# A change to a kernel

A Trainium2 kernel in raw Bass. Each change is traced through the code before it is run; then its result is given, and at the end why.

## The kernel

This version passes the check below.

~~~python
from contextlib import ExitStack
import concourse.bass as bass
from concourse import mybir
ALU = mybir.AluOpType
ACT = mybir.ActivationFunctionType
AX_X = mybir.AxisListType.X
F32 = mybir.dt.float32
F32R = mybir.dt.float32r
U32 = mybir.dt.uint32
P = 128
LORA_SCALING = 32.0 / 16
def cond_resid_kernel(
    nc: bass.Bass,
    x: bass.AP,
    cond: bass.AP,
    w_base: bass.AP,
    b_base: bass.AP,
    lora_a: bass.AP,
    lora_b: bass.AP,
    skill_gate: bass.AP,
    skill_up: bass.AP,
    skill_down: bass.AP,
    shared_gate: bass.AP,
    shared_up: bass.AP,
    shared_down: bass.AP,
    w_l2: bass.AP,
    mask_l2: bass.AP,
    bias_l2: bass.AP,
    w_l3: bass.AP,
    mask_l3: bass.AP,
    bias_l3: bass.AP,
    out: bass.AP,
):
    B, T, D = x.shape
    E = cond.shape[1]
    R = lora_a.shape[1]
    I = skill_gate.shape[2]
    assert D == P and E * R == P and T == 4 * P and B == 2
    NT = T // P
    NC = I // P
    UNITS = [(b, k) for b in range(B) for k in range(3)]
    STEPS = len(UNITS) * NC
    SLOTS = 3
    H_SLOTS = 4
    LAG = 3
    HALF = STEPS // B
    NSETS = 1 + 2 * B
    def weight_set(b, k):
        return 0 if k == 0 else 2 * b + k
    ctx = ExitStack()
    with ctx:
        def sb(name, shape, dt=F32):
            return ctx.enter_context(nc.sbuf_tensor(name, shape, dt))
        def sem(name):
            return ctx.enter_context(nc.semaphore(name))
        ident = sb("ident", [P, P])
        ones = sb("ones", [P, P])
        tiny = sb("tiny", [P, 3])
        x_nat = sb("x_nat", [P, B, NT, D])
        xT = sb("xT", [P, B, T])
        a_sb = sb("a_sb", [P, D])
        b_nat = sb("b_nat", [P, E, R])
        wbase_sb = sb("wbase_sb", [P, D])
        wbaseT = sb("wbaseT", [P, P])
        bT_w = sb("bT_w", [P, B, P])
        w0_eff = sb("w0_eff", [P, B, P])
        bias0 = sb("bias0", [P, 1])
        cond_col = sb("cond_col", [P, B])
        cond_row = sb("cond_row", [P, B, E])
        own_group = sb("own_group", [P, 1, E])
        cond_own = sb("cond_own", [P, B, E])
        top_val = sb("top_val", [P, B, 8])
        top_idx = sb("top_idx", [P, B, 8], U32)
        top_dif = sb("top_dif", [P, B, 8])
        top_exp = sb("top_exp", [P, B, 8])
        z_sum = sb("z_sum", [P, B, 1])
        z_inv = sb("z_inv", [P, B, 1])
        probs = sb("probs", [P, B, 2])
        pair_sum = sb("pair_sum", [P, B, 1])
        pair_inv = sb("pair_inv", [P, B, 1])
        route_w = sb("route_w", [P, B, 2])
        x1 = sb("x1", [P, B, T])
        x1_hi = sb("x1_hi", [P, B, T], F32R)
        x1_lo = sb("x1_lo", [P, B, T], F32R)
        w_raw = sb("w_raw", [P, NSETS, 3, I])
        w_hi = sb("w_hi", [P, NSETS, 3, I], F32R)
        w_lo = sb("w_lo", [P, NSETS, 3, I], F32R)
        gelu_g = sb("gelu_g", [P, SLOTS, T])
        h = sb("h", [P, H_SLOTS, T])
        h_hi = sb("h_hi", [P, H_SLOTS, T], F32R)
        h_lo = sb("h_lo", [P, H_SLOTS, T], F32R)
        gw = sb("gw", [P, 2, E, P])
        mask_nat = sb("mask_nat", [P, 2, P])
        wsum = sb("wsum", [P, 2, B, P])
        wmask = sb("wmask", [P, 2, B, P])
        wres = sb("wres", [P, 2, B, P])
        a3T = sb("a3T", [P, B, P])
        w23 = sb("w23", [P, B, P])
        bias2 = sb("bias2", [P, 1])
        bias2_b = sb("bias2_b", [P, P])
        bias3_b = sb("bias3_b", [P, P])
        bias23 = sb("bias23", [P, B, P])
        x2T = sb("x2T", [P, B, T])
        out_sb = sb("out_sb", [P, B, NT, D])
        def bank(name):
            return ctx.enter_context(nc.psum_tensor(name, [P, T], F32))
        gate_ps = [bank(f"gate_ps{i}") for i in range(SLOTS)]
        up_ps = [bank(f"up_ps{i}") for i in range(SLOTS)]
        acc_ps = [bank(f"acc_ps{b}") for b in range(B)]
        xT_ps = [[gate_ps[0], up_ps[2]], [acc_ps[1], acc_ps[1]]]
        bT_ps = gate_ps[1]
        wbaseT_ps = gate_ps[2]
        w0_ps = [up_ps[0], up_ps[1]]
        x1_ps = acc_ps
        fold_ps = acc_ps[0]
        tail_ps = [gate_ps[0], up_ps[0]]
        x_in = [sem(f"x_in{b}") for b in range(B)]
        condrow_in = sem("condrow_in")
        lora_a_in = sem("lora_a_in")
        lora_b_in = sem("lora_b_in")
        wbase_in = sem("wbase_in")
        bias0_in = sem("bias0_in")
        w_in = [[sem(f"w_in{s}_{m}") for m in range(3)] for s in range(NSETS)]
        gw_in = sem("gw_in")
        mask_in = sem("mask_in")
        bias23_in = sem("bias23_in")
        out_done = sem("out_done")
        tiny_ready = sem("tiny_ready")
        ident_ready = sem("ident_ready")
        ones_ready = sem("ones_ready")
        xT_ps_ready = sem("xT_ps_ready")
        xT_ready = sem("xT_ready")
        bT_ps_ready = sem("bT_ps_ready")
        bT_w_ready = sem("bT_w_ready")
        w0_ps_ready = sem("w0_ps_ready")
        w0_ready = sem("w0_ready")
        x1_ps_ready = sem("x1_ps_ready")
        x1_hi_ready = sem("x1_hi_ready")
        x1_ready = sem("x1_ready")
        x1_lo_ready = sem("x1_lo_ready")
        topk_step = sem("topk_step")
        top_exp_ready = sem("top_exp_ready")
        route_step = sem("route_step")
        w_hi_ready = sem("w_hi_ready")
        w_lo_ready = sem("w_lo_ready")
        gate_ready = sem("gate_ready")
        up_ready = sem("up_ready")
        gelu_done = sem("gelu_done")
        h_ready = sem("h_ready")
        h_hi_ready = sem("h_hi_ready")
        h_lo_by_dve = sem("h_lo_by_dve")
        h_lo_by_pool = sem("h_lo_by_pool")
        down_done = sem("down_done")
        select_step = sem("select_step")
        wbaseT_ps_ready = sem("wbaseT_ps_ready")
        wbaseT_ready = sem("wbaseT_ready")
        wsum_step = sem("wsum_step")
        wmask_ready = sem("wmask_ready")
        wres_ready = sem("wres_ready")
        bias2_b_ready = sem("bias2_b_ready")
        a3_ps_ready = sem("a3_ps_ready")
        a3_ready = sem("a3_ready")
        w23_ps_ready = sem("w23_ps_ready")
        w23_ready = sem("w23_ready")
        x2_ready = sem("x2_ready")
        out_ps_ready = sem("out_ps_ready")
        out_ready = sem("out_ready")
        SPLIT_AT = {3 * n + m: (ws, m) for n, ws in enumerate(range(1, NSETS)) for m in range(3)}
        ROW1_AT = 5
        FOLD_AT = 20
        SUMS_AT = {s: 2 for s in range(3, 13)} | {s: 3 for s in range(13, 17)}
        POOL_LO = (13, 15)
        def h_lo_made(s):
            if s in POOL_LO:
                return h_lo_by_pool, POOL_LO.index(s) + 1
            return h_lo_by_dve, s + 1 - sum(n < s for n in POOL_LO)
        CHAINS = 2 * B
        block = ctx.enter_context(nc.Block())
        @block.sync
        def _(sp):
            x_v = x.rearrange("b (p n) d -> b p n d", n=NT)
            sp.dma_start(x_nat[:, 0], x_v[0]).then_inc(x_in[0], 16)
            sp.dma_start(cond_row[:].rearrange("p b e -> p (b e)"),
                         cond.rearrange("b e -> (b e)").partition_broadcast(P)).then_inc(condrow_in, 16)
            sp.dma_start(a_sb[:], lora_a.rearrange("e r c -> (e r) c")).then_inc(lora_a_in, 16)
            sp.dma_start(w_raw[:, 0, 0], shared_gate).then_inc(w_in[0][0], 16)
            sp.dma_start(w_raw[:, 0, 1], shared_up).then_inc(w_in[0][1], 16)
            sp.dma_start(bias0[:], b_base.rearrange("(p a) -> p a", a=1)).then_inc(bias0_in, 16)
            sp.dma_start(w_raw[:, 0, 2].rearrange("p (c d) -> p c d", c=NC),
                         shared_down.rearrange("(c p) d -> p c d", p=P)).then_inc(w_in[0][2], 16)
            sp.dma_start(x_nat[:, 1], x_v[1]).then_inc(x_in[1], 16)
            def fetch_experts(b):
                for k in range(2):
                    e = sp.value_load(top_idx[0:1, b, k:k + 1], min_val=0, max_val=E - 1)
                    s = weight_set(b, k + 1)
                    sp.dma_start(w_raw[:, s, 0], skill_gate[bass.ds(e, 1)].rearrange("a h i -> (a h) i")) \
                        .then_inc(w_in[s][0], 16)
                    sp.dma_start(w_raw[:, s, 1], skill_up[bass.ds(e, 1)].rearrange("a h i -> (a h) i")) \
                        .then_inc(w_in[s][1], 16)
                    sp.dma_start(w_raw[:, s, 2].rearrange("p (c d) -> p c d", c=NC),
                                 skill_down[bass.ds(e, 1)].rearrange("a (c p) d -> p (a c) d", p=P)) \
                        .then_inc(w_in[s][2], 16)
            sp.wait_ge(topk_step, 2 * B)
            fetch_experts(0)
            for layer, (w, m) in enumerate([(w_l2, mask_l2), (w_l3, mask_l3)]):
                sp.dma_start(mask_nat[:, layer], m).then_inc(mask_in, 16)
                sp.dma_start(gw[:, layer], w.rearrange("g o t -> o g t")).then_inc(gw_in, 16)
            sp.dma_start(bias2[:], bias_l2.rearrange("(p a) -> p a", a=1)).then_inc(bias23_in, 16)
            sp.dma_start(bias3_b[:], bias_l3.partition_broadcast(P)).then_inc(bias23_in, 16)
            fetch_experts(1)
            out_v = out.rearrange("b (p n) d -> b p n d", n=NT)
            sp.wait_ge(out_ready, 1)
            sp.dma_start(out_v[0], out_sb[:, 0]).then_inc(out_done, 16)
            for half in range(2):
                sp.wait_ge(out_ready, 2 + half)
                ns = slice(half * NT // 2, (half + 1) * NT // 2)
                sp.dma_start(out_v[1][:, ns], out_sb[:, 1, ns]).then_inc(out_done, 16)
            sp.wait_ge(out_done, 48)
        @block.gpsimd
        def _(pool):
            nc.gpsimd.memset(tiny[:], 0.0).then_inc(tiny_ready, 1)
            nc.gpsimd.memset(ident[:], 0.0).then_inc(ident_ready, 1)
            pool.wait_ge(ident_ready, 1)
            nc.gpsimd.affine_select(out=ident[:], in_=ident[:], compare_op=ALU.not_equal, fill=1.0, base=0,
                                    pattern=[[-1, P]], channel_multiplier=1).then_inc(ident_ready, 1)
            nc.gpsimd.memset(ones[:], 1.0).then_inc(ones_ready, 1)
            def split_lo(ws, m):
                pool.wait_ge(w_in[ws][m], 16)
                pool.wait_ge(w_hi_ready, 3 * ws + m + 1)
                nc.gpsimd.tensor_tensor(w_lo[:, ws, m], w_raw[:, ws, m], w_hi[:, ws, m].bitcast(F32),
                                        ALU.subtract).then_inc(w_lo_ready, 1)
            for m in range(3):
                split_lo(0, m)
            for s in range(STEPS):
                if s in SPLIT_AT:
                    split_lo(*SPLIT_AT[s])
                if s in POOL_LO:
                    i = s % H_SLOTS
                    pool.wait_ge(h_ready, s + 1)
                    pool.wait_ge(h_hi_ready, s + 1)
                    pool.wait_ge(down_done, s - H_SLOTS + 1)
                    nc.gpsimd.tensor_tensor(h_lo[:, i], h[:, i], h_hi[:, i].bitcast(F32), ALU.subtract) \
                        .then_inc(h_lo_by_pool, 1)
            pool.wait_ge(bias23_in, 32)
            pool.wait_ge(ones_ready, 1)
            nc.gpsimd.tensor_scalar(bias2_b[:], ones[:], bias2[:, 0:1], 1.0, ALU.mult, ALU.mult) \
                .then_inc(bias2_b_ready, 1)
            pool.wait_ge(wsum_step, CHAINS * E)
            pool.wait_ge(ident_ready, 2)
            pool.wait_ge(mask_in, 32)
            for layer in (1, 0):
                for b in range(B):
                    nc.gpsimd.tensor_tensor(wmask[:, layer, b], wsum[:, layer, b], mask_nat[:, layer], ALU.mult) \
                        .then_inc(wmask_ready, 1)
            for n, layer in enumerate((1, 0)):
                for b in range(B):
                    pool.wait_ge(wmask_ready, B * n + b + 1)
                    nc.gpsimd.tensor_tensor(wres[:, layer, b], wmask[:, layer, b], ident[:], ALU.add) \
                        .then_inc(wres_ready, 1)
        @block.scalar
        def _(act):
            act.dma_start(b_nat[:], lora_b.rearrange("e o r -> o e r")).then_inc(lora_b_in, 16)
            act.dma_start(wbase_sb[:], w_base).then_inc(wbase_in, 16)
            act.wait_ge(tiny_ready, 1)
            nc.scalar.activation(tiny[:, 1:2], tiny[:, 0:1], ACT.Exp)
            act.wait_ge(xT_ps_ready, 1)
            nc.scalar.activation(xT[:, 0, 0:T // 2], xT_ps[0][0][:, 0:T // 2], ACT.Copy).then_inc(xT_ready, 1)
            def x1_upper(b):
                act.wait_ge(bias0_in, 16)
                act.wait_ge(x1_ps_ready, b + 1)
                nc.scalar.activation(x1_hi[:, b], x1_ps[b][:], ACT.Identity, bias=bias0[:, 0:1]) \
                    .then_inc(x1_hi_ready, 1)
            def w_split(s, m):
                act.wait_ge(w_in[s][m], 16)
                nc.scalar.activation(w_hi[:, s, m], w_raw[:, s, m], ACT.Copy).then_inc(w_hi_ready, 1)
            w_split(0, 0)
            w_split(0, 1)
            x1_upper(0)
            act.wait_ge(topk_step, 2 * B + 1)
            nc.scalar.activation(top_exp[:], top_dif[:], ACT.Exp).then_inc(top_exp_ready, 1)
            nc.scalar.activation(tiny[:, 2:3], tiny[:, 0:1], ACT.Gelu_apprx_tanh)
            w_split(0, 2)
            def h_upper(s):
                act.wait_ge(h_ready, s + 1)
                if s >= H_SLOTS:
                    act.wait_ge(down_done, s - H_SLOTS + 1)
                nc.scalar.activation(h_hi[:, s % H_SLOTS], h[:, s % H_SLOTS], ACT.Copy).then_inc(h_hi_ready, 1)
            for s in range(STEPS + 1):
                if s < STEPS:
                    act.wait_ge(gate_ready, s + 1)
                    if s >= SLOTS:
                        act.wait_ge(h_ready, s - SLOTS + 1)
                    nc.scalar.activation(gelu_g[:, s % SLOTS], gate_ps[s % SLOTS][:], ACT.Gelu_apprx_tanh) \
                        .then_inc(gelu_done, 1)
                if s >= 1:
                    h_upper(s - 1)
                if s in SPLIT_AT:
                    w_split(*SPLIT_AT[s])
                if s == ROW1_AT + 1:
                    act.wait_ge(xT_ps_ready, 2)
                    nc.scalar.activation(xT[:, 1], xT_ps[1][0][:], ACT.Copy).then_inc(xT_ready, 1)
                if s == ROW1_AT + 4:
                    x1_upper(1)
                if s == FOLD_AT:
                    act.wait_ge(a3_ps_ready, 1)
                    nc.scalar.activation(a3T[:].rearrange("p b t -> p (b t)"), fold_ps[:, 0:B * P], ACT.Copy) \
                        .then_inc(a3_ready, 1)
        @block.vector
        def _(dve):
            dve.wait_ge(ident_ready, 2)
            nc.vector.reduce_sum(own_group[:], ident[:].rearrange("p (a g o) -> p a g o", a=1, o=R), AX_X) \
                .then_inc(select_step, 1)
            dve.wait_ge(condrow_in, 16)
            dve.wait_ge(select_step, 1)
            nc.vector.tensor_tensor(cond_own[:], cond_row[:], own_group[:].to_broadcast([P, B, E]), ALU.mult) \
                .then_inc(select_step, 1)
            nc.vector.max(top_val[:, 0], cond_row[:, 0]).then_inc(topk_step, 1)
            dve.wait_ge(select_step, 2)
            nc.vector.reduce_sum(cond_col[:], cond_own[:], AX_X).then_inc(select_step, 1)
            nc.vector.max(top_val[:, 1], cond_row[:, 1]).then_inc(topk_step, 1)
            dve.wait_ge(topk_step, B)
            nc.vector.max_index(top_idx[:, 0], top_val[:, 0], cond_row[:, 0]).then_inc(topk_step, 1)
            dve.wait_ge(select_step, 3)
            dve.wait_ge(bT_ps_ready, 1)
            def weight_lora(b):
                nc.vector.tensor_scalar(bT_w[:, b], bT_ps[:, 0:P], cond_col[:, b:b + 1], LORA_SCALING,
                                        ALU.mult, ALU.mult).then_inc(bT_w_ready, 1)
            def layer0_weight(b):
                dve.wait_ge(w0_ps_ready, b + 1)
                nc.vector.tensor_tensor(w0_eff[:, b], w0_ps[b][:, 0:P], wbaseT[:], ALU.add).then_inc(w0_ready, 1)
            weight_lora(0)
            nc.vector.max_index(top_idx[:, 1], top_val[:, 1], cond_row[:, 1]).then_inc(topk_step, 1)
            dve.wait_ge(xT_ps_ready, 1)
            nc.vector.tensor_copy(xT[:, 0, T // 2:T], xT_ps[0][1][:, T // 2:T]).then_inc(xT_ready, 1)
            dve.wait_ge(wbaseT_ps_ready, 1)
            nc.vector.tensor_tensor(wbaseT[:], wbaseT_ps[:, 0:P], ident[:], ALU.add).then_inc(wbaseT_ready, 1)
            dve.wait_ge(wbaseT_ready, 1)
            layer0_weight(0)
            weight_lora(1)
            nc.vector.tensor_tensor(top_dif[:], top_val[:], top_val[:, :, 0:1].to_broadcast([P, B, 8]),
                                    ALU.subtract).then_inc(topk_step, 1)
            layer0_weight(1)
            def x1_lower(b):
                dve.wait_ge(x1_hi_ready, b + 1)
                nc.vector.tensor_scalar(x1[:, b], x1_ps[b][:], bias0[:, 0:1], None, ALU.add).then_inc(x1_ready, 1)
                dve.wait_ge(x1_ready, b + 1)
                nc.vector.tensor_tensor(x1_lo[:, b], x1[:, b], x1_hi[:, b].bitcast(F32), ALU.subtract) \
                    .then_inc(x1_lo_ready, 1)
            dve.wait_ge(bias0_in, 16)
            x1_lower(0)
            def routing_weights():
                done = [0]
                def route(instruction):
                    done[0] += 1
                    instruction.then_inc(route_step, 1)
                    dve.wait_ge(route_step, done[0])
                dve.wait_ge(top_exp_ready, 1)
                route(nc.vector.reduce_sum(z_sum[:], top_exp[:], AX_X))
                route(nc.vector.reciprocal(z_inv[:], z_sum[:]))
                route(nc.vector.tensor_tensor(probs[:], top_exp[:, :, 0:2], z_inv[:].to_broadcast([P, B, 2]), ALU.mult))
                route(nc.vector.reduce_sum(pair_sum[:], probs[:], AX_X))
                route(nc.vector.reciprocal(pair_inv[:], pair_sum[:]))
                route(nc.vector.tensor_tensor(route_w[:], probs[:], pair_inv[:].to_broadcast([P, B, 2]), ALU.mult))
            assert sum(SUMS_AT.values()) == CHAINS * E
            def group_sums(first, count):
                for n in range(first, first + count):
                    g, layer, b = n // CHAINS, n % CHAINS // B, n % B
                    scalar = cond_row[:, b, g:g + 1]
                    dve.wait_ge(gw_in, 32)
                    if g == 0:
                        nc.vector.tensor_scalar(wsum[:, layer, b], gw[:, layer, g], scalar, None, ALU.mult) \
                            .then_inc(wsum_step, 1)
                    else:
                        dve.wait_ge(wsum_step, n - CHAINS + 1)
                        nc.vector.scalar_tensor_tensor(wsum[:, layer, b], gw[:, layer, g], scalar, wsum[:, layer, b],
                                                       ALU.mult, ALU.add).then_inc(wsum_step, 1)
            def h_product(s):
                b, k = UNITS[s // NC]
                i, j = s % SLOTS, s % H_SLOTS
                dve.wait_ge(up_ready, s + 1)
                dve.wait_ge(gelu_done, s + 1)
                if s >= H_SLOTS:
                    dve.wait_ge(h_hi_ready, s - H_SLOTS + 1)
                    dve.wait_ge(*h_lo_made(s - H_SLOTS))
                if k == 0:
                    nc.vector.tensor_tensor(h[:, j], up_ps[i][:], gelu_g[:, i], ALU.mult).then_inc(h_ready, 1)
                else:
                    nc.vector.scalar_tensor_tensor(h[:, j], up_ps[i][:], route_w[:, b, k - 1:k], gelu_g[:, i],
                                                   ALU.mult, ALU.mult).then_inc(h_ready, 1)
            def h_lower(s):
                i = s % H_SLOTS
                dve.wait_ge(h_ready, s + 1)
                dve.wait_ge(h_hi_ready, s + 1)
                if s >= H_SLOTS:
                    dve.wait_ge(down_done, s - H_SLOTS + 1)
                nc.vector.tensor_tensor(h_lo[:, i], h[:, i], h_hi[:, i].bitcast(F32), ALU.subtract) \
                    .then_inc(h_lo_by_dve, 1)
            def add_bias_out(b, bank, n0, n1):
                m = n1 - n0
                nc.vector.tensor_tensor(out_sb[:, b, n0:n1], bank[:, 0:m * P].rearrange("p (n o) -> p n o", n=m),
                                        bias23[:, b:b + 1].to_broadcast([P, m, P]), ALU.add).then_inc(out_ready, 1)
            for s in range(STEPS + 1):
                if s < STEPS:
                    h_product(s)
                if s >= 1 and s - 1 not in POOL_LO:
                    h_lower(s - 1)
                if s == 2:
                    routing_weights()
                if s == ROW1_AT + 4:
                    x1_lower(1)
                if s in SUMS_AT:
                    group_sums(sum(n for t, n in SUMS_AT.items() if t < s), SUMS_AT[s])
                if s == HALF + 3:
                    dve.wait_ge(down_done, HALF)
                    nc.vector.tensor_tensor(x2T[:, 0], acc_ps[0][:], x1[:, 0], ALU.add).then_inc(x2_ready, 1)
                if s == FOLD_AT + 3:
                    dve.wait_ge(w23_ps_ready, 1)
                    nc.vector.tensor_copy(w23[:].rearrange("p b o -> p (b o)"), fold_ps[:, 0:B * P]) \
                        .then_inc(w23_ready, 1)
                    dve.wait_ge(bias23_in, 32)
                    for b in range(B):
                        nc.vector.tensor_tensor(bias23[:, b], fold_ps[:, (B + b) * P:(B + b + 1) * P], bias3_b[:],
                                                ALU.add).then_inc(w23_ready, 1)
            dve.wait_ge(out_ps_ready, 1)
            dve.wait_ge(w23_ready, 1 + B)
            add_bias_out(0, acc_ps[0], 0, NT)
            dve.wait_ge(down_done, STEPS)
            for half in range(2):
                ts = slice(half * T // 2, (half + 1) * T // 2)
                nc.vector.tensor_tensor(x2T[:, 1, ts], acc_ps[1][:, ts], x1[:, 1, ts], ALU.add).then_inc(x2_ready, 1)
            for half in range(2):
                dve.wait_ge(out_ps_ready, 2 + half)
                add_bias_out(1, tail_ps[half], half * NT // 2, (half + 1) * NT // 2)
        @block.tensor
        def _(pe):
            mm = nc.tensor.matmul
            pe.wait_ge(ident_ready, 2)
            def keep_busy(times):
                for _ in range(times):
                    nc.tensor.transpose(xT_ps[1][0][:, 0:P], ident[:], ident[:])
            keep_busy(9)
            def transpose_x(b, ns):
                pe.wait_ge(x_in[b], 16)
                for n in ns:
                    last = nc.tensor.transpose(xT_ps[b][2 * n // NT][:, n * P:(n + 1) * P], x_nat[:, b, n], ident[:])
                if n == NT - 1:
                    last.then_inc(xT_ps_ready, 1)
            def layer0(b):
                pe.wait_ge(w0_ready, b + 1)
                pe.wait_ge(xT_ready, b + 2)
                mm(x1_ps[b][:], w0_eff[:, b], xT[:, b], start=True, stop=True).then_inc(x1_ps_ready, 1)
            transpose_x(0, range(0, NT // 2))
            pe.wait_ge(lora_b_in, 16)
            nc.tensor.transpose(bT_ps[:, 0:P], b_nat[:].rearrange("p e r -> p (e r)"), ident[:]) \
                .then_inc(bT_ps_ready, 1)
            transpose_x(0, range(NT // 2, NT))
            def lora(b):
                pe.wait_ge(bT_w_ready, b + 1)
                mm(w0_ps[b][:, 0:P], a_sb[:], bT_w[:, b], start=True, stop=True).then_inc(w0_ps_ready, 1)
            pe.wait_ge(wbase_in, 16)
            nc.tensor.transpose(wbaseT_ps[:, 0:P], wbase_sb[:], ident[:]).then_inc(wbaseT_ps_ready, 1)
            pe.wait_ge(lora_a_in, 16)
            keep_busy(2)
            lora(0)
            keep_busy(3)
            layer0(0)
            lora(1)
            def product(s, m, part):
                b, k = UNITS[s // NC]
                ws, c = weight_set(b, k), s % NC
                cols = slice(c * P, (c + 1) * P)
                ps = (gate_ps, up_ps)[m][s % SLOTS]
                if part == 0:
                    if s >= SLOTS:
                        pe.wait_ge((gelu_done, h_ready)[m], s - SLOTS + 1)
                    pe.wait_ge(w_hi_ready, 3 * ws + m + 1)
                    pe.wait_ge(x1_hi_ready, b + 1)
                    mm(ps[:], w_hi[:, ws, m, cols], x1_hi[:, b], start=True, stop=False)
                elif part == 1:
                    pe.wait_ge(w_lo_ready, 3 * ws + m + 1)
                    mm(ps[:], w_lo[:, ws, m, cols], x1_hi[:, b], start=False, stop=False)
                else:
                    pe.wait_ge(x1_lo_ready, b + 1)
                    mm(ps[:], w_hi[:, ws, m, cols], x1_lo[:, b], start=False, stop=True) \
                        .then_inc((gate_ready, up_ready)[m], 1)
            def down(s):
                b, k = UNITS[s // NC]
                ws, c, i = weight_set(b, k), s % NC, s % H_SLOTS
                cols = slice(c * P, (c + 1) * P)
                first, final = s % HALF == 0, s % HALF == HALF - 1
                pe.wait_ge(w_lo_ready, 3 * ws + 3)
                pe.wait_ge(h_hi_ready, s + 1)
                mm(acc_ps[b][:], w_hi[:, ws, 2, cols], h_hi[:, i], start=first, stop=False)
                mm(acc_ps[b][:], w_lo[:, ws, 2, cols], h_hi[:, i], start=False, stop=False)
                pe.wait_ge(*h_lo_made(s))
                mm(acc_ps[b][:], w_hi[:, ws, 2, cols], h_lo[:, i], start=False, stop=final).then_inc(down_done, 1)
            def output(b, bank, ns):
                for j, n in enumerate(ns):
                    last = mm(bank[:, j * P:(j + 1) * P], x2T[:, b, n * P:(n + 1) * P], w23[:, b],
                              start=True, stop=True)
                last.then_inc(out_ps_ready, 1)
            pe.wait_ge(w0_ready, B)
            for s in range(SLOTS):
                for m in range(2):
                    product(s, m, 0)
            for s in range(SLOTS):
                for m in range(2):
                    for part in (1, 2):
                        product(s, m, part)
            pe.wait_ge(x1_ready, 1)
            for s in range(SLOTS, STEPS + LAG):
                if s < STEPS:
                    for m in range(2):
                        for part in range(3):
                            product(s, m, part)
                if s == ROW1_AT:
                    transpose_x(1, range(NT))
                if s == ROW1_AT + 3:
                    layer0(1)
                if s == FOLD_AT - 1:
                    pe.wait_ge(x2_ready, 1)
                    pe.wait_ge(wres_ready, B)
                    for b in range(B):
                        last = nc.tensor.transpose(fold_ps[:, b * P:(b + 1) * P], wres[:, 1, b], ident[:])
                    last.then_inc(a3_ps_ready, 1)
                if s == FOLD_AT + 2:
                    pe.wait_ge(a3_ready, 1)
                    pe.wait_ge(wres_ready, 2 * B)
                    pe.wait_ge(bias2_b_ready, 1)
                    for b in range(B):
                        mm(fold_ps[:, b * P:(b + 1) * P], wres[:, 0, b], a3T[:, b], start=True, stop=True)
                        last = mm(fold_ps[:, (B + b) * P:(B + b + 1) * P], bias2_b[:], a3T[:, b],
                                  start=True, stop=True)
                    last.then_inc(w23_ps_ready, 1)
                if s == HALF + LAG:
                    pe.wait_ge(x1_ready, 2)
                if s == STEPS + LAG - 1:
                    pe.wait_ge(w23_ready, 1 + B)
                    output(0, acc_ps[0], range(NT))
                down(s - LAG)
            for half in range(2):
                pe.wait_ge(x2_ready, 2 + half)
                output(1, tail_ps[half], range(half * NT // 2, (half + 1) * NT // 2))
_INS = ["x", "cond_8", "L0_cond_W_base", "L0_cond_b_base", "L0_cond_As", "L0_cond_Bs",
        "L1_cond_skill_gate", "L1_cond_skill_up", "L1_cond_skill_down",
        "L1_cond_shared_gate", "L1_cond_shared_up", "L1_cond_shared_down",
        "L2_cond_weight", "L2_cond_mask", "L2_cond_bias", "L3_cond_weight", "L3_cond_mask", "L3_cond_bias"]
def kernel(**inputs):
    import numpy as np
    import concourse.bacc as bacc
    from concourse.bass_utils import run_bass_kernel_spmd
    nc = bacc.Bacc("TRN2", target_bir_lowering=False, num_devices=1)
    arrays, args = {}, []
    for name in _INS:
        a = np.ascontiguousarray(inputs[name])
        arrays[f"in_{name}"] = a
        args.append(nc.dram_tensor(f"in_{name}", a.shape, mybir.dt.from_np(a.dtype), kind="ExternalInput").ap())
    args.append(nc.dram_tensor("out", inputs["x"].shape, F32, kind="ExternalOutput").ap())
    cond_resid_kernel(nc, *args)
    r = run_bass_kernel_spmd(nc, [arrays], core_ids=[0])
    return r.results[0]["out"]
~~~

## The check

Each version is built for the chip and then run in the instruction-level simulator with its race detector on. The run must end, and the outputs must be finite and agree with the reference within bounds. A version can fail by a data race, a semaphore race, a deadlock, NaN or inf, wrong values, a read of memory that it has not written, or a refusal by the build. The simulator fills memory that was never written with NaN and refuses most reads of bytes that still belong to an earlier tile. The race detector takes semaphore waits and drains, with what follows from them, as order. Queue order serves between TensorE's matmuls and transposes, except in the row-tile case below; on another engine it does not order a compute instruction's write after an earlier compute instruction's read, whatever the distance. It also counts as data races, when nothing orders them, two engines on one PSUM bank and 32-partition quadrant, reads included; two matmuls from different row tiles of one tiling mode into one bank and quadrant; and two Pool instructions in which different Q7 cores both read or both write the same 16 partitions, the cores being counted from each operand's start partition. A wait on an engine's compute instruction covers its earlier compute instructions. Most reads of SBUF or PSUM bytes last written under another tensor's name are refused, padding included.

## Change 1, to the kernel above

~~~diff
--- before.py
+++ after.py
@@ -54,14 +54,12 @@
         def sem(name):
             return ctx.enter_context(nc.semaphore(name))
         ident = sb("ident", [P, P])
-        ones = sb("ones", [P, P])
         tiny = sb("tiny", [P, 3])
         x_nat = sb("x_nat", [P, B, NT, D])
         xT = sb("xT", [P, B, T])
         a_sb = sb("a_sb", [P, D])
         b_nat = sb("b_nat", [P, E, R])
         wbase_sb = sb("wbase_sb", [P, D])
-        wbaseT = sb("wbaseT", [P, P])
         bT_w = sb("bT_w", [P, B, P])
         w0_eff = sb("w0_eff", [P, B, P])
         bias0 = sb("bias0", [P, 1])
@@ -102,6 +100,7 @@
         bias23 = sb("bias23", [P, B, P])
         x2T = sb("x2T", [P, B, T])
         out_sb = sb("out_sb", [P, B, NT, D])
+        ones = nc.const_aps.tensor(1.0, (P, P), F32)
         def bank(name):
             return ctx.enter_context(nc.psum_tensor(name, [P, T], F32))
         gate_ps = [bank(f"gate_ps{i}") for i in range(SLOTS)]
@@ -109,9 +108,9 @@
         acc_ps = [bank(f"acc_ps{b}") for b in range(B)]
         xT_ps = [[gate_ps[0], up_ps[2]], [acc_ps[1], acc_ps[1]]]
         bT_ps = gate_ps[1]
-        wbaseT_ps = gate_ps[2]
+        busy_ps = gate_ps[2]
         w0_ps = [up_ps[0], up_ps[1]]
-        x1_ps = acc_ps
+        x1_ps = [[acc_ps[0], acc_ps[1]], [acc_ps[1]]]
         fold_ps = acc_ps[0]
         tail_ps = [gate_ps[0], up_ps[0]]
         x_in = [sem(f"x_in{b}") for b in range(B)]
@@ -127,7 +126,6 @@
         out_done = sem("out_done")
         tiny_ready = sem("tiny_ready")
         ident_ready = sem("ident_ready")
-        ones_ready = sem("ones_ready")
         xT_ps_ready = sem("xT_ps_ready")
         xT_ready = sem("xT_ready")
         bT_ps_ready = sem("bT_ps_ready")
@@ -152,8 +150,6 @@
         h_lo_by_pool = sem("h_lo_by_pool")
         down_done = sem("down_done")
         select_step = sem("select_step")
-        wbaseT_ps_ready = sem("wbaseT_ps_ready")
-        wbaseT_ready = sem("wbaseT_ready")
         wsum_step = sem("wsum_step")
         wmask_ready = sem("wmask_ready")
         wres_ready = sem("wres_ready")
@@ -174,15 +170,20 @@
             if s in POOL_LO:
                 return h_lo_by_pool, POOL_LO.index(s) + 1
             return h_lo_by_dve, s + 1 - sum(n < s for n in POOL_LO)
+        def x1_columns(b, half):
+            n = T // len(x1_ps[b])
+            return slice(half * n, (half + 1) * n)
+        BUSY = (12, 0, 2, 5, 1)
+        BUSY_COLUMNS = 64
         CHAINS = 2 * B
         block = ctx.enter_context(nc.Block())
         @block.sync
         def _(sp):
             x_v = x.rearrange("b (p n) d -> b p n d", n=NT)
+            sp.dma_start(b_nat[:], lora_b.rearrange("e o r -> o e r")).then_inc(lora_b_in, 16)
             sp.dma_start(x_nat[:, 0], x_v[0]).then_inc(x_in[0], 16)
-            sp.dma_start(cond_row[:].rearrange("p b e -> p (b e)"),
-                         cond.rearrange("b e -> (b e)").partition_broadcast(P)).then_inc(condrow_in, 16)
             sp.dma_start(a_sb[:], lora_a.rearrange("e r c -> (e r) c")).then_inc(lora_a_in, 16)
+            sp.dma_start(wbase_sb[:], w_base).then_inc(wbase_in, 16)
             sp.dma_start(w_raw[:, 0, 0], shared_gate).then_inc(w_in[0][0], 16)
             sp.dma_start(w_raw[:, 0, 1], shared_up).then_inc(w_in[0][1], 16)
             sp.dma_start(bias0[:], b_base.rearrange("(p a) -> p a", a=1)).then_inc(bias0_in, 16)
@@ -200,7 +201,7 @@
                     sp.dma_start(w_raw[:, s, 2].rearrange("p (c d) -> p c d", c=NC),
                                  skill_down[bass.ds(e, 1)].rearrange("a (c p) d -> p (a c) d", p=P)) \
                         .then_inc(w_in[s][2], 16)
-            sp.wait_ge(topk_step, 2 * B)
+            sp.wait_ge(topk_step, 2 * B + 1)
             fetch_experts(0)
             for layer, (w, m) in enumerate([(w_l2, mask_l2), (w_l3, mask_l3)]):
                 sp.dma_start(mask_nat[:, layer], m).then_inc(mask_in, 16)
@@ -223,7 +224,6 @@
             pool.wait_ge(ident_ready, 1)
             nc.gpsimd.affine_select(out=ident[:], in_=ident[:], compare_op=ALU.not_equal, fill=1.0, base=0,
                                     pattern=[[-1, P]], channel_multiplier=1).then_inc(ident_ready, 1)
-            nc.gpsimd.memset(ones[:], 1.0).then_inc(ones_ready, 1)
             def split_lo(ws, m):
                 pool.wait_ge(w_in[ws][m], 16)
                 pool.wait_ge(w_hi_ready, 3 * ws + m + 1)
@@ -242,8 +242,7 @@
                     nc.gpsimd.tensor_tensor(h_lo[:, i], h[:, i], h_hi[:, i].bitcast(F32), ALU.subtract) \
                         .then_inc(h_lo_by_pool, 1)
             pool.wait_ge(bias23_in, 32)
-            pool.wait_ge(ones_ready, 1)
-            nc.gpsimd.tensor_scalar(bias2_b[:], ones[:], bias2[:, 0:1], 1.0, ALU.mult, ALU.mult) \
+            nc.gpsimd.tensor_scalar(bias2_b[:], ones, bias2[:, 0:1], 1.0, ALU.mult, ALU.mult) \
                 .then_inc(bias2_b_ready, 1)
             pool.wait_ge(wsum_step, CHAINS * E)
             pool.wait_ge(ident_ready, 2)
@@ -259,26 +258,26 @@
                         .then_inc(wres_ready, 1)
         @block.scalar
         def _(act):
-            act.dma_start(b_nat[:], lora_b.rearrange("e o r -> o e r")).then_inc(lora_b_in, 16)
-            act.dma_start(wbase_sb[:], w_base).then_inc(wbase_in, 16)
+            act.dma_start(cond_row[:].rearrange("p b e -> p (b e)"),
+                          cond.rearrange("b e -> (b e)").partition_broadcast(P)).then_inc(condrow_in, 16)
             act.wait_ge(tiny_ready, 1)
             nc.scalar.activation(tiny[:, 1:2], tiny[:, 0:1], ACT.Exp)
-            act.wait_ge(xT_ps_ready, 1)
-            nc.scalar.activation(xT[:, 0, 0:T // 2], xT_ps[0][0][:, 0:T // 2], ACT.Copy).then_inc(xT_ready, 1)
-            def x1_upper(b):
-                act.wait_ge(bias0_in, 16)
-                act.wait_ge(x1_ps_ready, b + 1)
-                nc.scalar.activation(x1_hi[:, b], x1_ps[b][:], ACT.Identity, bias=bias0[:, 0:1]) \
-                    .then_inc(x1_hi_ready, 1)
+            act.wait_ge(topk_step, B + 1)
+            nc.scalar.activation(top_exp[:], top_dif[:], ACT.Exp).then_inc(top_exp_ready, 1)
+            nc.scalar.activation(tiny[:, 2:3], tiny[:, 0:1], ACT.Gelu_apprx_tanh)
             def w_split(s, m):
                 act.wait_ge(w_in[s][m], 16)
                 nc.scalar.activation(w_hi[:, s, m], w_raw[:, s, m], ACT.Copy).then_inc(w_hi_ready, 1)
+            def x1_upper(b):
+                act.wait_ge(bias0_in, 16)
+                for half, bank in enumerate(x1_ps[b]):
+                    ts = x1_columns(b, half)
+                    act.wait_ge(x1_ps_ready, 2 * b + half + 1)
+                    nc.scalar.activation(x1_hi[:, b, ts], bank[:, 0:ts.stop - ts.start], ACT.Identity,
+                                         bias=bias0[:, 0:1]).then_inc(x1_hi_ready, 1)
             w_split(0, 0)
+            x1_upper(0)
             w_split(0, 1)
-            x1_upper(0)
-            act.wait_ge(topk_step, 2 * B + 1)
-            nc.scalar.activation(top_exp[:], top_dif[:], ACT.Exp).then_inc(top_exp_ready, 1)
-            nc.scalar.activation(tiny[:, 2:3], tiny[:, 0:1], ACT.Gelu_apprx_tanh)
             w_split(0, 2)
             def h_upper(s):
                 act.wait_ge(h_ready, s + 1)
@@ -297,7 +296,7 @@
                 if s in SPLIT_AT:
                     w_split(*SPLIT_AT[s])
                 if s == ROW1_AT + 1:
-                    act.wait_ge(xT_ps_ready, 2)
+                    act.wait_ge(xT_ps_ready, 3)
                     nc.scalar.activation(xT[:, 1], xT_ps[1][0][:], ACT.Copy).then_inc(xT_ready, 1)
                 if s == ROW1_AT + 4:
                     x1_upper(1)
@@ -318,32 +317,34 @@
             dve.wait_ge(select_step, 2)
             nc.vector.reduce_sum(cond_col[:], cond_own[:], AX_X).then_inc(select_step, 1)
             nc.vector.max(top_val[:, 1], cond_row[:, 1]).then_inc(topk_step, 1)
-            dve.wait_ge(topk_step, B)
-            nc.vector.max_index(top_idx[:, 0], top_val[:, 0], cond_row[:, 0]).then_inc(topk_step, 1)
-            dve.wait_ge(select_step, 3)
-            dve.wait_ge(bT_ps_ready, 1)
             def weight_lora(b):
                 nc.vector.tensor_scalar(bT_w[:, b], bT_ps[:, 0:P], cond_col[:, b:b + 1], LORA_SCALING,
                                         ALU.mult, ALU.mult).then_inc(bT_w_ready, 1)
+            dve.wait_ge(select_step, 3)
+            dve.wait_ge(bT_ps_ready, 1)
+            weight_lora(0)
+            dve.wait_ge(topk_step, B)
+            nc.vector.tensor_tensor(top_dif[:], top_val[:], top_val[:, :, 0:1].to_broadcast([P, B, 8]),
+                                    ALU.subtract).then_inc(topk_step, 1)
+            for b in range(B):
+                nc.vector.max_index(top_idx[:, b], top_val[:, b], cond_row[:, b]).then_inc(topk_step, 1)
+            for half in range(2):
+                ts = slice(half * T // 2, (half + 1) * T // 2)
+                dve.wait_ge(xT_ps_ready, half + 1)
+                nc.vector.tensor_copy(xT[:, 0, ts], xT_ps[0][half][:, ts]).then_inc(xT_ready, 1)
+            weight_lora(1)
             def layer0_weight(b):
                 dve.wait_ge(w0_ps_ready, b + 1)
-                nc.vector.tensor_tensor(w0_eff[:, b], w0_ps[b][:, 0:P], wbaseT[:], ALU.add).then_inc(w0_ready, 1)
-            weight_lora(0)
-            nc.vector.max_index(top_idx[:, 1], top_val[:, 1], cond_row[:, 1]).then_inc(topk_step, 1)
-            dve.wait_ge(xT_ps_ready, 1)
-            nc.vector.tensor_copy(xT[:, 0, T // 2:T], xT_ps[0][1][:, T // 2:T]).then_inc(xT_ready, 1)
-            dve.wait_ge(wbaseT_ps_ready, 1)
-            nc.vector.tensor_tensor(wbaseT[:], wbaseT_ps[:, 0:P], ident[:], ALU.add).then_inc(wbaseT_ready, 1)
-            dve.wait_ge(wbaseT_ready, 1)
-            layer0_weight(0)
-            weight_lora(1)
-            nc.vector.tensor_tensor(top_dif[:], top_val[:], top_val[:, :, 0:1].to_broadcast([P, B, 8]),
-                                    ALU.subtract).then_inc(topk_step, 1)
-            layer0_weight(1)
+                nc.vector.tensor_tensor(w0_eff[:, b], w0_ps[b][:, 0:P], ident[:], ALU.add).then_inc(w0_ready, 1)
+            for b in range(B):
+                layer0_weight(b)
             def x1_lower(b):
-                dve.wait_ge(x1_hi_ready, b + 1)
-                nc.vector.tensor_scalar(x1[:, b], x1_ps[b][:], bias0[:, 0:1], None, ALU.add).then_inc(x1_ready, 1)
-                dve.wait_ge(x1_ready, b + 1)
+                for half, bank in enumerate(x1_ps[b]):
+                    ts = x1_columns(b, half)
+                    dve.wait_ge(x1_hi_ready, 2 * b + half + 1)
+                    nc.vector.tensor_scalar(x1[:, b, ts], bank[:, 0:ts.stop - ts.start], bias0[:, 0:1], None,
+                                            ALU.add).then_inc(x1_ready, 1)
+                dve.wait_ge(x1_ready, 2 + b)
                 nc.vector.tensor_tensor(x1_lo[:, b], x1[:, b], x1_hi[:, b].bitcast(F32), ALU.subtract) \
                     .then_inc(x1_lo_ready, 1)
             dve.wait_ge(bias0_in, 16)
@@ -413,7 +414,7 @@
                 if s == HALF + 3:
                     dve.wait_ge(down_done, HALF)
                     nc.vector.tensor_tensor(x2T[:, 0], acc_ps[0][:], x1[:, 0], ALU.add).then_inc(x2_ready, 1)
-                if s == FOLD_AT + 3:
+                if s == FOLD_AT + 2:
                     dve.wait_ge(w23_ps_ready, 1)
                     nc.vector.tensor_copy(w23[:].rearrange("p b o -> p (b o)"), fold_ps[:, 0:B * P]) \
                         .then_inc(w23_ready, 1)
@@ -434,37 +435,41 @@
         @block.tensor
         def _(pe):
             mm = nc.tensor.matmul
-            pe.wait_ge(ident_ready, 2)
             def keep_busy(times):
                 for _ in range(times):
-                    nc.tensor.transpose(xT_ps[1][0][:, 0:P], ident[:], ident[:])
-            keep_busy(9)
+                    mm(busy_ps[:, 0:BUSY_COLUMNS], ones, ones[:, 0:BUSY_COLUMNS], start=True, stop=True)
             def transpose_x(b, ns):
                 pe.wait_ge(x_in[b], 16)
                 for n in ns:
                     last = nc.tensor.transpose(xT_ps[b][2 * n // NT][:, n * P:(n + 1) * P], x_nat[:, b, n], ident[:])
-                if n == NT - 1:
-                    last.then_inc(xT_ps_ready, 1)
+                last.then_inc(xT_ps_ready, 1)
+            def layer0_weight(b):
+                pe.wait_ge(bT_w_ready, b + 1)
+                pe.wait_ge(lora_a_in, 16)
+                mm(w0_ps[b][:, 0:P], a_sb[:], bT_w[:, b], start=True, stop=False)
+                pe.wait_ge(wbase_in, 16)
+                mm(w0_ps[b][:, 0:P], wbase_sb[:], ident[:], start=False, stop=True).then_inc(w0_ps_ready, 1)
             def layer0(b):
                 pe.wait_ge(w0_ready, b + 1)
                 pe.wait_ge(xT_ready, b + 2)
-                mm(x1_ps[b][:], w0_eff[:, b], xT[:, b], start=True, stop=True).then_inc(x1_ps_ready, 1)
-            transpose_x(0, range(0, NT // 2))
+                for half, bank in enumerate(x1_ps[b]):
+                    ts = x1_columns(b, half)
+                    mm(bank[:, 0:ts.stop - ts.start], w0_eff[:, b], xT[:, b, ts], start=True, stop=True) \
+                        .then_inc(x1_ps_ready, 1)
+            keep_busy(BUSY[0])
+            pe.wait_ge(ident_ready, 2)
             pe.wait_ge(lora_b_in, 16)
             nc.tensor.transpose(bT_ps[:, 0:P], b_nat[:].rearrange("p e r -> p (e r)"), ident[:]) \
                 .then_inc(bT_ps_ready, 1)
+            keep_busy(BUSY[1])
+            transpose_x(0, range(0, NT // 2))
             transpose_x(0, range(NT // 2, NT))
-            def lora(b):
-                pe.wait_ge(bT_w_ready, b + 1)
-                mm(w0_ps[b][:, 0:P], a_sb[:], bT_w[:, b], start=True, stop=True).then_inc(w0_ps_ready, 1)
-            pe.wait_ge(wbase_in, 16)
-            nc.tensor.transpose(wbaseT_ps[:, 0:P], wbase_sb[:], ident[:]).then_inc(wbaseT_ps_ready, 1)
-            pe.wait_ge(lora_a_in, 16)
-            keep_busy(2)
-            lora(0)
-            keep_busy(3)
+            keep_busy(BUSY[2])
+            layer0_weight(0)
+            keep_busy(BUSY[3])
             layer0(0)
-            lora(1)
+            layer0_weight(1)
+            keep_busy(BUSY[4])
             def product(s, m, part):
                 b, k = UNITS[s // NC]
                 ws, c = weight_set(b, k), s % NC
@@ -474,7 +479,7 @@
                     if s >= SLOTS:
                         pe.wait_ge((gelu_done, h_ready)[m], s - SLOTS + 1)
                     pe.wait_ge(w_hi_ready, 3 * ws + m + 1)
-                    pe.wait_ge(x1_hi_ready, b + 1)
+                    pe.wait_ge(x1_hi_ready, b + 2)
                     mm(ps[:], w_hi[:, ws, m, cols], x1_hi[:, b], start=True, stop=False)
                 elif part == 1:
                     pe.wait_ge(w_lo_ready, 3 * ws + m + 1)
@@ -500,14 +505,14 @@
                               start=True, stop=True)
                 last.then_inc(out_ps_ready, 1)
             pe.wait_ge(w0_ready, B)
-            for s in range(SLOTS):
-                for m in range(2):
+            for m in range(2):
+                for s in range(SLOTS):
                     product(s, m, 0)
             for s in range(SLOTS):
                 for m in range(2):
                     for part in (1, 2):
                         product(s, m, part)
-            pe.wait_ge(x1_ready, 1)
+            pe.wait_ge(x1_ready, 2)
             for s in range(SLOTS, STEPS + LAG):
                 if s < STEPS:
                     for m in range(2):
@@ -533,7 +538,7 @@
                                   start=True, stop=True)
                     last.then_inc(w23_ps_ready, 1)
                 if s == HALF + LAG:
-                    pe.wait_ge(x1_ready, 2)
+                    pe.wait_ge(x1_ready, 3)
                 if s == STEPS + LAG - 1:
                     pe.wait_ge(w23_ready, 1 + B)
                     output(0, acc_ps[0], range(NT))
~~~

### Trace

1. Inventory, in diff order.
- `ones` and `wbaseT` SBUF tensors go; `ones = nc.const_aps.tensor(1.0, (P, P), F32)` arrives.
- `busy_ps = gate_ps[2]` replaces `wbaseT_ps`; `x1_ps` becomes `[[acc_ps[0], acc_ps[1]], [acc_ps[1]]]`.
- Semaphores `ones_ready`, `wbaseT_ps_ready`, `wbaseT_ready` go; `x1_columns`, `BUSY`, `BUSY_COLUMNS` arrive.
- SP takes the `b_nat` and `wbase_sb` loads, ACT takes `cond_row`; SP waits `topk_step` 5.
- Pool loses a memset and one wait.
- ACT moves the top-k Exp to the front, loses its xT copy for row 0, splits `x1_upper`, and waits `xT_ps_ready` 3.
- DVE reorders top-k and LoRA, copies both halves of `xT`, adds `ident` in `layer0_weight`, splits `x1_lower`, and moves the w23 copy to FOLD_AT+2.
- PE: new `keep_busy`, an increment per `transpose_x` call, base weight accumulated into `w0_ps`, split `layer0`, product order, waits `x1_hi_ready` b+2 and `x1_ready` 2 and 3.

2. Constant operand. Who writes `ones` before PE's first `keep_busy(12)`, which precedes every PE wait? No line of this block does; the bytes are the builder's constant, whose setup is not printed. Shape is [128,128] fp32, and the slice `ones[:, 0:64]` gives 64 output columns, one bank. Pool reads it from SBUF with a pointer scalar `bias2[:, 0:1]`, after `bias23_in` 32. Nothing printed shows the constant unready.

3. Busy bank. `keep_busy` writes gate_ps[2] columns 0..63, with no reader. Calls are 12, 0, 2, 5, 1, all before `product(2, 0, 0)`, whose `start=True` takes the whole bank. The Trainium skill's PSUM page states that TensorE writes land in issue order and that `first_mm` clears the bank's bits, so the leftover does not enter the gate sum.

4. DMA moves. Each load keeps its own semaphore: `b_nat` to `lora_b_in`, `wbase_sb` to `wbase_in`, `cond_row` to `condrow_in`, 16 each. Consumers wait 16. ACT issues `cond_row` before its first wait, so DVE's `condrow_in` does not depend on later ACT work.

5. `topk_step` recounted. DVE increments: max row 0 gives 1, max row 1 gives 2, `top_dif` gives 3, `max_index` rows 0 and 1 give 4 and 5. DVE waits 2 before reading `top_val`. ACT waits B+1=3, exactly `top_dif`. SP waits 2B+1=5, after both indices. All increments are DVE's, in queue order, so no threshold can be met by another engine.
Can ACT's early wait close a cycle? `top_dif` follows `weight_lora(0)`, needing `bT_ps_ready` from PE, which needs `ident_ready` 2 and `lora_b_in`. None needs ACT beyond the DMA already issued.

6. Row-0 transposes. For n=0,1 `2*n//NT` is 0, so gate_ps[0] columns 0..255 and `xT_ps_ready` 1; for n=2,3 it is 1, so up_ps[2] columns 256..511 and 2. DVE copies half 0 after 1, while PE writes the other bank. `xT_ready` becomes 2. Row 1 calls once with n=0..3: `xT_ps_ready` 3, matching ACT. ACT's increment is the third on `xT_ready`; is it unordered with DVE's two? PE passes `xT_ready` 2 in `layer0(0)` before the row-1 transposes, and ACT waits for those, so the third follows. `layer0(1)` waits 3.
Overwrite of gate_ps[0] and up_ps[2] by products comes after `pe.wait_ge(w0_ready, B)`, whose second DVE increment is later than both copies.

7. LoRA and base weight. `bT_ps` is gate_ps[1]; `weight_lora(1)` reads it before DVE's `layer0_weight` calls, thus before PE passes `w0_ready` 2 and writes gate_ps[1]. PE computes `a_sb.T @ bT_w` with start, then adds `wbase_sb.T @ ident`, the base transpose. DVE adds `ident`. That equals the former `lora + wbaseT + ident`. Only the second matmul increments `w0_ps_ready`. Row 0 uses up_ps[0], row 1 up_ps[1], so DVE reading one does not meet PE writing the other. `ident` was awaited at 2 by both engines.
Order: DVE needs `xT_ps_ready` 2 before `weight_lora(1)`; PE issues both transposes before `layer0_weight(0)`. `layer0(0)` waits `w0_ready` 1, which DVE gives without `layer0_weight(1)`. No cycle.

8. Split layer 0. b=0: width 256, acc_ps[0] columns 0..255 take xT 0..255, acc_ps[1] columns 0..255 take xT 256..511; `x1_ps_ready` 1, 2. ACT waits 1 then 2, giving `x1_hi_ready` 1, 2. DVE waits 1 then 2.
Is there a bank conflict? ACT reading acc_ps[0] overlaps PE on acc_ps[1]; DVE reads acc_ps[0] only after ACT's first half finished, and acc_ps[1] only after its second. Different banks at every overlap. b=1: width 512, thresholds 2+0+1=3 throughout, `x1_ready` 2+1=3.
`x1_lo` of row 0 waits `x1_ready` 2, both halves. PE's `x1_ready` 2 precedes `down(0)` on acc_ps[0] and the row-1 transposes on acc_ps[1] at s=5. `layer0(1)` rewrites acc_ps[1] after `xT_ready` 3, when ACT's copy is done. At s=HALF+LAG PE waits 3 before `down` touches acc_ps[1].

9. Products. Part 0 waits `x1_hi_ready` 2 for b=0 and 3 for b=1. Gates for s=0..2 need `w_hi_ready` 1, ups need 2. ACT order is split 0, `x1_upper(0)`, splits 1 and 2, so counts stay 1, 2, 3. Six groups are open in six different banks, and parts 1 and 2 close them in the old order. ACT's wait on `x1_ps_ready` 2 precedes all of these on PE, so no loop.

10. Earlier fold copy. SPLIT_AT and SUMS_AT fit NC=4: STEPS 24, HALF 12. DVE at s=22 has done `h_product(22)` and `h_lower(21)`, then waits `w23_ps_ready`. PE at s=22 issues product 22 first, then needs `a3_ready` (ACT at s=20), `wres_ready` 4 and `bias2_b_ready` (Pool). Pool needs `wsum_step` 32, reached at DVE s=16, and its last `h_lo` is step 15. ACT at s=20 needs h of 17 and of 19. None needs DVE past s=22. `down(19)` needs `h_lower(19)`, issued at DVE s=20. PE writes acc_ps[0] again only after `w23_ready` 3.

11. Unwaited overwrites on one queue: new DVE and ACT outputs (`xT`, `x1`, `x1_hi`, `top_dif`) are each written once per region, so no write follows an earlier read there.

12. Weighing. No fault follows from the printed lines. The riskiest new access is row 0's second half in acc_ps[1], shared by PE, ACT and DVE; `dve.wait_ge(x1_hi_ready, 2 * b + half + 1)` and `pe.wait_ge(x1_ready, 2)` close it. The remaining doubt is the constant's setup, which is not printed. The forecast is a pass.

Verdict before the run: it passes the check (chance of passing: 88 in 100).

### Result

The version passed the check.

## Why change 1 passed

A near version failed with a data race:

~~~text
RaceCondition: Single-core race (core 0)
READ(top_idx) without proper synchronization with prior op WRITE(top_idx) which is DVE instruction #10, but this READ is only synchronized with DVE instructions through #9.
Prior Instruction I-423 : DVE MaxIndex out=[dt.uint32@top_idx_set+8:[[16, 128], [1, 8]]] in=[dt.float32@top_val_set+8:[[16, 128], [1, 8]], dt.float32@cond_row_set+8:[[16, 128], [1, 8]]]  update:S[topk_step]++1
Current Instruction I-101 :  SP TensorLoad out=[R[SP_tmp_load_top_idx_100]] in=[dt.uint32@top_idx_set+8:[[16, 1], [1, 1]]] 
~~~

From that version to this one (the hunks that bear on the fault; 8 others are left out):

~~~diff
--- before.py
+++ after.py
@@ -202,5 +202,5 @@
                                  skill_down[bass.ds(e, 1)].rearrange("a (c p) d -> p (a c) d", p=P)) \
                         .then_inc(w_in[s][2], 16)
-            sp.wait_ge(topk_step, 2 * B)
+            sp.wait_ge(topk_step, 2 * B + 1)
             fetch_experts(0)
             for layer, (w, m) in enumerate([(w_l2, mask_l2), (w_l3, mask_l3)]):
~~~

The easiest place to break was the recounted `topk_step`. In this version `top_dif` moves ahead of both `max_index` calls, so DVE's increments are max row 0 (1), max row 1 (2), `top_dif` (3), index row 0 (4) and index row 1 (5). SP reads `top_idx` for both rows with one wait, and `sp.wait_ge(topk_step, 2 * B + 1)` asks for 5, so row 1 is covered.

The near version kept `sp.wait_ge(topk_step, 2 * B)`, which is 4 and covers only row 0. Its message fits exactly. It names the write of row 1's indices, at `top_idx_set+8`, as DVE instruction #10; the near version's DVE lines are among the hunks left out, so that number is the message's and not a count from printed code. The unsynchronized read is `top_idx_set+8`, row 1's first index, taken by `value_load` in `fetch_experts(1)`; the sync reaches only #9.

The original kernel also waits for 4, but there both `max_index` calls came before `top_dif`, so 4 covered them, and ACT waited 5 for `top_dif`. Here ACT waits `B + 1`, which is 3.

The deciding rule comes from the check and the message: a wait on an engine's compute instruction covers that engine's compute instructions up to the increment it names, and no later one. Whether the near version's read would be stale on a chip is not run.

The trace in hindsight. The forecast was right. Step 5 decided it: it recounted `topk_step` as 1 to 5 and matched SP's 5, ACT's 3 and DVE's 2 to the instructions they cover.

Step 10 rests on `NC=4`, which is inferred because the size of `skill_gate` is not printed; `E` = 8 does follow from the `SUMS_AT` assertion, 32 over `CHAINS` = 4. Step 2 left the constant's setup open; the pass settles that the check accepts its reads by TensorE and Pool. The riskiest access named in step 12, the shared `acc_ps[1]`, is closed by its lines, though the near version's fault lay in `topk_step`.

To carry over. When instructions that increment one shared semaphore are reordered, renumber every increment and check each waiter, on every engine, against the last instruction whose result it reads.
